# A change to a kernel

A Trainium2 kernel in Tile for eight cores. Each change is traced through the code before it is run; then its result is given, and at the end why.

## The inputs

From the reference program:

~~~python
kernel_name = 'mk_cond_seq_d2_seqx_r2_972a48'
~~~

The reference program's inputs, by name, type and shape, before any split over the cores:

~~~text
x: bfloat16 [8, 512, 512]
cond_256: bfloat16 [8, 128]
L0_cond_attn_gamma_w: bfloat16 [512, 128]
L0_cond_attn_beta_w: bfloat16 [512, 128]
L0_cond_W_q: bfloat16 [512, 512]
L0_cond_W_k: bfloat16 [512, 512]
L0_cond_W_v: bfloat16 [512, 512]
L0_cond_W_o: bfloat16 [512, 512]
L0_cond_attn_alpha_w: bfloat16 [512, 128]
L0_cond_ffn_gamma_w: bfloat16 [512, 128]
L0_cond_ffn_beta_w: bfloat16 [512, 128]
L0_cond_gate_w: bfloat16 [2048, 512]
L0_cond_hidden_w: bfloat16 [2048, 512]
L0_cond_out_w: bfloat16 [512, 2048]
L0_cond_out_b: bfloat16 [512]
L0_cond_ffn_alpha_w: bfloat16 [512, 128]
L1_cond_norm_w: bfloat16 [512, 128]
L1_cond_up_w: bfloat16 [4096, 512]
L1_cond_down_w: bfloat16 [512, 2048]
~~~

## The kernel

This version passes the check below.

~~~python
from concourse import mybir
import concourse.bass as bass
from concourse.masks import make_identity
AF = mybir.ActivationFunctionType
ALU = mybir.AluOpType
AX = mybir.AxisListType
ET = mybir.EngineType
BF = mybir.dt.bfloat16
F16 = mybir.dt.float16
F32 = mybir.dt.float32
def input_shard_spec():
    return {
        "x": (("core_a", "core_b", "hbm"), None, None),
        "cond_256": (("core_a", "core_b", "hbm"), None),
    }
def kernel(tc, ins, outs):
    nc = tc.nc
    P = 128
    SC = float((16 / 512) ** 0.5)
    x = ins["x"]
    cond = ins["cond_256"]
    out = outs[0]
    from contextlib import ExitStack
    with ExitStack() as es:
        wp = es.enter_context(tc.sbuf_pool(name="wp", bufs=1))
        sp = es.enter_context(tc.sbuf_pool(name="sp", bufs=1))
        rp = es.enter_context(tc.sbuf_pool(name="rp", bufs=2))
        pp = es.enter_context(tc.sbuf_pool(name="pp", bufs=3))
        ps_s = es.enter_context(tc.psum_pool(name="ps_s", bufs=3))
        ps_o = es.enter_context(tc.psum_pool(name="ps_o", bufs=1))
        ps_t = es.enter_context(tc.psum_pool(name="ps_t", bufs=1))
        ps_m = es.enter_context(tc.psum_pool(name="ps_m", bufs=3))
        es.enter_context(tc.manual_schedule(engines={ET.SP}))
        xs = sp.tile([P, 4, 512], BF, name="xs")
        tT = sp.tile([P, 1], BF, name="tT")
        nc.scalar.dma_start(out=xs[:], in_=x[0].rearrange("(t p) d -> p t d", p=P))
        nc.scalar.dma_start(out=tT[:], in_=cond.rearrange("b c -> c b"))
        outb = sp.tile([P, 512], BF, name="outb")
        modw = {}
        def load_mod(key):
            t = sp.tile([P, 512], BF, tag="modw", bufs=4, name="mw_" + key)
            nc.sync.dma_start_transpose(out=t[:].rearrange("p (a r) -> p a r", a=1), in_=ins[key][:, :])
            modw[key] = t
        load_mod("L0_cond_attn_gamma_w")
        load_mod("L0_cond_attn_beta_w")
        def wtile(key, rows):
            return wp.tile([P, 4, rows], BF, name="w_" + key)
        wA = wp.tile([P, 4, 4, 512], BF, tag="wA", name="wA")
        WqT, WkT, WvT, WoT = (wA[:, i] for i in range(4))
        gT = wtile("gate", 2048)
        hT_w = wtile("hid", 2048)
        upT = wtile("up", 4096)
        outT = wp.tile([P, 16, 512], BF, name="w_out")
        dnT = wp.tile([P, 16, 512], BF, name="w_dn")
        nc.sync.dma_start_transpose(out=WqT, in_=ins["L0_cond_W_q"][:, :])
        nc.sync.dma_start_transpose(out=WkT, in_=ins["L0_cond_W_k"][:, :])
        nc.sync.dma_start_transpose(out=WvT, in_=ins["L0_cond_W_v"][:, :])
        nc.sync.dma_start_transpose(out=WoT, in_=ins["L0_cond_W_o"][:, :])
        load_mod("L0_cond_attn_alpha_w")
        def thunk_rows(dst, key, r0, n):
            def f():
                nc.sync.dma_start_transpose(out=dst[:, :, r0:r0 + n], in_=ins[key][r0:r0 + n, :])
            return f
        def thunk_cols(dst, key, c0, n):
            def f():
                nc.sync.dma_start_transpose(out=dst[:, c0:c0 + n, :], in_=ins[key][:, c0 * 128:(c0 + n) * 128])
            return f
        queue = []
        queue.append(lambda: [load_mod(k) for k in ("L0_cond_ffn_gamma_w", "L0_cond_ffn_beta_w", "L0_cond_ffn_alpha_w", "L1_cond_norm_w")])
        for i in range(4):
            queue.append(thunk_rows(gT, "L0_cond_gate_w", i * 512, 512))
            queue.append(thunk_rows(hT_w, "L0_cond_hidden_w", i * 512, 512))
        for i in range(4):
            queue.append(thunk_cols(outT, "L0_cond_out_w", i * 4, 4))
        for i in range(8):
            queue.append(thunk_rows(upT, "L1_cond_up_w", (i // 2) * 512 + (i % 2) * 2048, 512))
        for i in range(4):
            queue.append(thunk_cols(dnT, "L1_cond_down_w", i * 4, 4))
        def pop(n):
            for _ in range(n):
                if queue:
                    queue.pop(0)()
        ident = sp.tile([P, P], F16, name="ident")
        make_identity(nc, ident[:])
        mhalf = sp.tile([P, 4], F32, name="mhalf")
        nc.gpsimd.memset(mhalf[:], -0.5)
        ones_f = sp.tile([P, P], F32, name="ones_f")
        nc.gpsimd.memset(ones_f[:], 1.0)
        m1536 = sp.tile([P, 1], F32, name="m1536")
        nc.gpsimd.memset(m1536[:], -1536.0)
        trep = sp.tile([P, P], BF, name="trep")
        nc.vector.tensor_scalar(out=trep[:], in0=ones_f[:], scalar1=tT[:, 0:1], scalar2=None, op0=ALU.mult)
        nc.gpsimd.dma_start(out=outb[:], in_=ins["L0_cond_out_b"].rearrange("(a d) -> a d", a=1).broadcast_to([P, 512]))
        cv = sp.tile([P, 20], F32, name="cv")
        def modvec(i, key):
            pc = ps_m.tile([P, 512], F32, tag="mm", name="pc")
            for c in range(4):
                nc.tensor.matmul(pc[:, c:c + 1], lhsT=modw[key][:, c * 128:(c + 1) * 128], rhs=tT[:, 0:1], start=True, stop=True)
            if i == 4:
                nc.vector.tensor_scalar(out=cv[:, 16:20], in0=pc[:, 0:4], scalar1=1.0, scalar2=None, op0=ALU.add)
            else:
                nc.vector.tensor_copy(cv[:, 4 * i:4 * i + 4], pc[:, 0:4])
        def alphavec(key, name):
            a = sp.tile([P, 512], F32, name=name)
            pc = ps_m.tile([P, 512], F32, tag="mm", name="pca")
            nc.tensor.matmul(pc[:], lhsT=trep[:], rhs=modw[key][:], start=True, stop=True)
            nc.scalar.copy(a[:], pc[:])
            return a
        def rstd_of(src, name):
            junk = rp.tile([P, 512], BF, tag="junk", name="junk")
            ss = rp.tile([P, 2], F32, tag="ss", bufs=4, name="ss")
            nc.scalar.activation(out=junk[:], in_=src, func=AF.Square, accum_out=ss[:, 0:1])
            nc.gpsimd.tensor_scalar(out=ss[:, 1:2], in0=ss[:, 0:1], scalar1=1.0 / 512, scalar2=1e-6, op0=ALU.mult, op1=ALU.add)
            rs = rp.tile([P, 1], F32, tag="rs", bufs=4, name="rs")
            nc.gpsimd.tensor_tensor(out=rs[:], in0=ss[:, 1:2], in1=mhalf[:, 0:1], op=ALU.pow)
            return rs
        def norm_T(src_of, tiles, dst, col0, gcol, bcol):
            n = len(tiles)
            for i, t in enumerate(tiles):
                rs = rstd_of(src_of(t), "n")
                xn = rp.tile([P, 512], F16, tag="xn", name="xn")
                nc.vector.tensor_scalar(out=xn[:], in0=src_of(t), scalar1=rs[:, 0:1], scalar2=None, op0=ALU.mult)
                pt = ps_t.tile([P, 4, 128], F16, tag="pt", name="pt")
                for c in range(4):
                    nc.tensor.transpose(out=pt[:, c, :], in_=xn[:, c * 128:(c + 1) * 128], identity=ident[:])
                for c in range(4):
                    o = dst[:, c, col0 + i * 128:col0 + (i + 1) * 128]
                    if bcol is None:
                        nc.scalar.activation(out=o, in_=pt[:, c, :], func=AF.Copy, scale=cv[:, gcol + c:gcol + c + 1])
                    else:
                        nc.scalar.activation(out=o, in_=pt[:, c, :], func=AF.Identity, scale=cv[:, gcol + c:gcol + c + 1], bias=cv[:, bcol + c:bcol + c + 1])
        modvec(0, "L0_cond_attn_gamma_w")
        modvec(1, "L0_cond_attn_beta_w")
        h1T = sp.tile([P, 4, 512], F16, tag="hT", name="h1T")
        norm_T(lambda t: xs[:, t, :], range(4), h1T, 0, 0, 4)
        QT = sp.tile([P, 4, 512], F16, name="QT")
        KT = sp.tile([P, 4, 512], F16, name="KT")
        V = sp.tile([P, 4, 512], F16, tag="V", name="V")
        def proj_q(g):
            p = ps_m.tile([P, 512], F32, tag="mm", name="pq")
            for c in range(4):
                nc.tensor.matmul(p[:], lhsT=WqT[:, c, g * 128:(g + 1) * 128], rhs=h1T[:, c, :], start=c == 0, stop=c == 3)
            nc.scalar.activation(out=QT[:, g, :], in_=p[:], func=AF.Copy, scale=SC)
        def proj_k(g):
            p = ps_m.tile([P, 512], F32, tag="mm", name="pk")
            for c in range(4):
                nc.tensor.matmul(p[:], lhsT=WkT[:, c, g * 128:(g + 1) * 128], rhs=h1T[:, c, :], start=c == 0, stop=c == 3)
            nc.scalar.copy(KT[:, g, :], p[:])
        def proj_v(t):
            p = ps_m.tile([P, 512], F32, tag="mm", name="pv")
            for c in range(4):
                nc.tensor.matmul(p[:], lhsT=h1T[:, c, t * 128:(t + 1) * 128], rhs=WvT[:, c, :], start=c == 0, stop=c == 3)
            nc.vector.tensor_copy(V[:, t, :], p[:])
        x1 = sp.tile([P, 4, 512], F32, name="x1")
        x2 = x1
        h2T = sp.tile([P, 4, 512], F16, name="h2T")
        woF = sp.tile([P, 4, 512], F16, name="woF")
        def attn_group(qt, g, rsum):
            nm = rp.tile([P, 4], F32, tag="nm", bufs=4, name="nm")
            pr = pp.tile([P, 4, 512], F16, tag="pr", name="pr")
            for j in range(4):
                s = ps_s.tile([P, 512], F32, tag="s", name="s")
                nc.tensor.matmul(s[:], lhsT=QT[32 * j:32 * j + 32, g, qt * 128:(qt + 1) * 128], rhs=KT[32 * j:32 * j + 32, g, :], start=True, stop=True)
                nc.vector.tensor_reduce(out=nm[:, j:j + 1], in_=s[:], axis=AX.X, op=ALU.max, negate=True)
                nc.scalar.activation(out=pr[:, j, :], in_=s[:], func=AF.Exp, bias=nm[:, j:j + 1], scale=1.0, accum_out=rsum[:, 4 * g + j:4 * g + j + 1])
            pT = pp.tile([P, 16, 128], F16, tag="pT", name="pT")
            nc.sync.dma_start_transpose(out=pT[:], in_=pr[:].rearrange("p a b -> p (a b)"))
            return pT
        def av_group(po, g, pT):
            for j in range(4):
                h = 4 * g + j
                for kt in range(4):
                    nc.tensor.matmul(po[:, h * 32:(h + 1) * 32], lhsT=pT[:, j * 4 + kt, :], rhs=V[:, kt, h * 32:(h + 1) * 32], start=kt == 0, stop=kt == 3)
        def attn_finish(qt, po, rsum):
            rec = rp.tile([P, 16], F32, tag="rec", name="rec")
            nc.vector.reciprocal(rec[:], rsum[:])
            o = rp.tile([P, 512], F16, tag="xn", name="osb")
            nc.vector.tensor_tensor(out=o[:].rearrange("p (h d) -> p h d", h=16), in0=po[:].rearrange("p (h d) -> p h d", h=16),
                                    in1=rec[:].rearrange("p (h a) -> p h a", a=1).broadcast_to([P, 16, 32]), op=ALU.mult)
            pt = ps_t.tile([P, 4, 128], F16, tag="pt", name="pto")
            for c in range(4):
                nc.tensor.transpose(out=pt[:, c, :], in_=o[:, c * 128:(c + 1) * 128], identity=ident[:])
            oT = rp.tile([P, 4, 128], F16, tag="oT", name="oT")
            nc.scalar.copy(oT[:], pt[:])
            py = ps_m.tile([P, 512], F32, tag="mm", name="py")
            for c in range(4):
                nc.tensor.matmul(py[:], lhsT=oT[:, c, :], rhs=woF[:, c, :], start=c == 0, stop=c == 3)
            nc.vector.tensor_tensor(out=x1[:, qt, :], in0=py[:], in1=xs[:, qt, :], op=ALU.add)
        for g in range(4):
            proj_q(g)
            proj_k(g)
        for t in range(4):
            proj_v(t)
        pop(1)
        for qt in range(4):
            rsum = rp.tile([P, 16], F32, tag="rsum", name="rsum")
            po = ps_o.tile([P, 512], F32, tag="po", name="po")
            for g in range(4):
                pT = attn_group(qt, g, rsum)
                av_group(po, g, pT)
                pop(1 if qt < 3 else 2)
            if qt == 0:
                a_bc = alphavec("L0_cond_attn_alpha_w", "a_bc")
                for c in range(4):
                    nc.gpsimd.tensor_tensor(out=woF[:, c, :], in0=WoT[:, c, :], in1=a_bc[:], op=ALU.mult)
                f_bc = alphavec("L0_cond_ffn_alpha_w", "f_bc")
                modvec(2, "L0_cond_ffn_gamma_w")
                modvec(3, "L0_cond_ffn_beta_w")
                modvec(4, "L1_cond_norm_w")
            attn_finish(qt, po, rsum)
            norm_T(lambda t: x1[:, t, :], [qt], h2T, qt * 128, 8, 12)
        pop(100)
        fb = sp.tile([P, 512], F32, name="fb")
        nc.gpsimd.tensor_tensor(out=fb[:], in0=outb[:], in1=f_bc[:], op=ALU.mult)
        for c in range(16):
            nc.gpsimd.tensor_tensor(out=outT[:, c, :].bitcast(F16), in0=outT[:, c, :], in1=f_bc[:], op=ALU.mult)
        gtall = wp.tile([P, 2, 16, 256], BF, tag="wA", name="gtall")
        def ffn(half):
            t0 = half * 256
            gt = gtall[:, half]
            for fc in range(8):
                pg = ps_m.tile([P, 2, 256], F32, tag="mm", name="pg")
                ph = ps_m.tile([P, 2, 256], F32, tag="mm", name="ph")
                for k in range(2):
                    f = (fc * 2 + k) * 128
                    for c in range(4):
                        nc.tensor.matmul(pg[:, k, :], lhsT=gT[:, c, f:f + 128], rhs=h2T[:, c, t0:t0 + 256], start=c == 0, stop=c == 3)
                sil = rp.tile([P, 2, 256], F32, tag="sil", name="sil")
                nc.scalar.activation(out=sil[:], in_=pg[:], func=AF.Silu)
                for k in range(2):
                    f = (fc * 2 + k) * 128
                    for c in range(4):
                        nc.tensor.matmul(ph[:, k, :], lhsT=hT_w[:, c, f:f + 128], rhs=h2T[:, c, t0:t0 + 256], start=c == 0, stop=c == 3)
                nc.vector.tensor_tensor(out=gt[:, fc * 2:fc * 2 + 2, :], in0=ph[:], in1=sil[:], op=ALU.mult)
            for i in range(2):
                t = half * 2 + i
                xb = rp.tile([P, 512], F32, tag="xb", name="xb")
                nc.gpsimd.tensor_tensor(out=xb[:], in0=x1[:, t, :], in1=fb[:], op=ALU.add)
                py = ps_m.tile([P, 512], F32, tag="mm", name="pf")
                for f in range(16):
                    nc.tensor.matmul(py[:], lhsT=gt[:, f, i * 128:(i + 1) * 128], rhs=outT[:, f, :].bitcast(F16), start=f == 0, stop=f == 15)
                nc.vector.tensor_tensor(out=x2[:, t, :], in0=py[:], in1=xb[:], op=ALU.add)
        ffn(0)
        ffn(1)
        ab = sp.tile([P, 8], F32, name="ab")
        for i in range(8):
            jb = rp.tile([P, 1024], BF, tag="jb", bufs=1, name="jb")
            nc.scalar.activation(out=jb[:], in_=dnT[:, 2 * i:2 * i + 2, :].rearrange("p a b -> p (a b)"), func=AF.Abs, accum_out=ab[:, i:i + 1])
        asum = sp.tile([P, 1], F32, name="asum")
        nc.vector.tensor_reduce(out=asum[:], in_=ab[:], axis=AX.X, op=ALU.add)
        pws = ps_m.tile([P, 512], F32, tag="mm", name="pws")
        nc.tensor.matmul(pws[:, 0:1], lhsT=ones_f[:], rhs=asum[:], start=True, stop=True)
        wm = sp.tile([P, 1], F32, name="wm")
        nc.vector.tensor_scalar(out=wm[:], in0=pws[:, 0:1], scalar1=1.0 / (512 * 2048), scalar2=1e-5, op0=ALU.mult, op1=ALU.max)
        ws = sp.tile([P, 1], F32, name="ws")
        nc.vector.reciprocal(ws[:], wm[:])
        for i in range(8):
            wa = rp.tile([P, 1024], F16, tag="wa", bufs=1, name="wa")
            src = dnT[:, 2 * i:2 * i + 2, :].rearrange("p a b -> p (a b)")
            dst = src
            nc.gpsimd.tensor_scalar(out=wa[:], in0=src, scalar1=ws[:, 0:1], scalar2=1536.0, op0=ALU.mult, op1=ALU.add)
            nc.gpsimd.tensor_scalar(out=wa[:], in0=wa[:], scalar1=1535.0, scalar2=1537.0, op0=ALU.max, op1=ALU.min)
            nc.gpsimd.tensor_scalar(out=dst, in0=wa[:], scalar1=-1536.0, scalar2=None, op0=ALU.add)
        h3T = sp.tile([P, 4, 512], F16, tag="hT", name="h3T")
        mine = sp.tile([P, 4, 512], BF, tag="V", name="mine")
        def l1(t):
            norm_T(lambda tt: x2[:, tt, :], [t], h3T, t * 128, 16, None)
            hb = pp.tile([P, 2048], BF, tag="pr", name="hb")
            am = rp.tile([P, 4], F32, tag="am", name="am")
            am4 = rp.tile([P, 4], F32, tag="am4", name="am4")
            for s in range(4):
                pg = ps_m.tile([P, 512], F32, tag="mm", name="pgl")
                for c in range(4):
                    nc.tensor.matmul(pg[:], lhsT=h3T[:, c, t * 128:(t + 1) * 128], rhs=upT[:, c, 2048 + s * 512:2048 + (s + 1) * 512], start=c == 0, stop=c == 3)
                ge = rp.tile([P, 512], F32, tag="sil", name="ge")
                nc.scalar.activation(out=ge[:], in_=pg[:], func=AF.Gelu)
                pv = ps_m.tile([P, 512], F32, tag="mm", name="pvl")
                for c in range(4):
                    nc.tensor.matmul(pv[:], lhsT=h3T[:, c, t * 128:(t + 1) * 128], rhs=upT[:, c, s * 512:(s + 1) * 512], start=c == 0, stop=c == 3)
                nc.vector.tensor_tensor(out=hb[:, s * 512:(s + 1) * 512], in0=pv[:], in1=ge[:], op=ALU.mult)
                nc.vector.tensor_reduce(out=am4[:, s:s + 1], in_=hb[:, s * 512:(s + 1) * 512], axis=AX.X, op=ALU.max, apply_absolute_value=True)
            nc.vector.tensor_reduce(out=am[:, 0:1], in_=am4[:], axis=AX.X, op=ALU.max)
            nc.vector.tensor_scalar(out=am[:, 1:2], in0=am[:, 0:1], scalar1=1e-5, scalar2=1.0 / 127, op0=ALU.max, op1=ALU.mult)
            nc.vector.reciprocal(am[:, 2:3], am[:, 1:2])
            nc.vector.tensor_tensor(out=am[:, 3:4], in0=am[:, 1:2], in1=wm[:], op=ALU.mult)
            hq = hb[:].bitcast(F16)
            nc.vector.tensor_scalar(out=hq, in0=hb[:], scalar1=am[:, 2:3], scalar2=1536.0, op0=ALU.mult, op1=ALU.add)
            hqT = pp.tile([P, 16, 128], BF, tag="pT", name="hqT")
            for q in range(4):
                pt = ps_t.tile([P, 4, 128], F16, tag="pt", name="ptq")
                for k in range(4):
                    nc.tensor.transpose(out=pt[:, k, :], in_=hq[:, (4 * q + k) * 128:(4 * q + k + 1) * 128], identity=ident[:])
                nc.scalar.activation(out=hqT[:, 4 * q:4 * q + 4, :], in_=pt[:], func=AF.Identity, bias=m1536[:, 0:1], scale=1.0)
            py = ps_m.tile([P, 512], F32, tag="mm", name="pd")
            for f in range(16):
                nc.tensor.matmul(py[:], lhsT=hqT[:, f, :], rhs=dnT[:, f, :], start=f == 0, stop=f == 15)
            nc.vector.scalar_tensor_tensor(out=mine[:, t, :], in0=py[:], scalar=am[:, 3:4], in1=x2[:, t, :], op0=ALU.mult, op1=ALU.add)
        for t in range(4):
            l1(t)
        every = [(gT if t < 2 else hT_w)[:, 2 * (t % 2):2 * (t % 2) + 2, :].rearrange("p a (b d) -> p (a b) d", d=512) for t in range(4)]
        with tc.collective(replica_groups=[list(range(8))], shared_outs=every, sems=4) as cc:
            sems = cc.sems
            for t in range(4):
                cc.remote_dma_broadcast_einops(every[t], mine[:, t, :], remote_sem=sems[t], repeat="R p f -> S p R f")
            for t in range(4):
                cc.wait_inc(sems[t], 16, acquire=[every[t]])
        for t in range(4):
            nc.sync.dma_start(out=out[:, t * 128:(t + 1) * 128, :].rearrange("r p d -> p r d"), in_=every[t])
~~~

## The check

Each version is built for the chip and then run in the instruction-level simulator with its race detector on. The run must end, and the outputs must be finite and agree with the reference within bounds. A version can fail by a data race, a semaphore race, a deadlock, NaN or inf, wrong values, a read of memory that it has not written, or a refusal by the build. The simulator fills memory that was never written with NaN and refuses most reads of bytes that still belong to an earlier tile. Tile gives a tile its slot at its first write; tiles of one tag take their slots in the order in which the code first writes them, while other ready work may be reordered; a deadlock over slots is found when the kernel is built.

## Change 1, to the kernel above

~~~diff
--- before.py
+++ after.py
@@ -33,12 +33,12 @@
         es.enter_context(tc.manual_schedule(engines={ET.SP}))
         xs = sp.tile([P, 4, 512], BF, name="xs")
         tT = sp.tile([P, 1], BF, name="tT")
-        nc.scalar.dma_start(out=xs[:], in_=x[0].rearrange("(t p) d -> p t d", p=P))
         nc.scalar.dma_start(out=tT[:], in_=cond.rearrange("b c -> c b"))
+        nc.sync.dma_start(out=xs[:], in_=x[0].rearrange("(t p) d -> p t d", p=P))
         outb = sp.tile([P, 512], BF, name="outb")
         modw = {}
         def load_mod(key):
-            t = sp.tile([P, 512], BF, tag="modw", bufs=4, name="mw_" + key)
+            t = sp.tile([P, 512], BF, name="mw_" + key)
             nc.sync.dma_start_transpose(out=t[:].rearrange("p (a r) -> p a r", a=1), in_=ins[key][:, :])
             modw[key] = t
         load_mod("L0_cond_attn_gamma_w")
@@ -55,8 +55,6 @@
         nc.sync.dma_start_transpose(out=WqT, in_=ins["L0_cond_W_q"][:, :])
         nc.sync.dma_start_transpose(out=WkT, in_=ins["L0_cond_W_k"][:, :])
         nc.sync.dma_start_transpose(out=WvT, in_=ins["L0_cond_W_v"][:, :])
-        nc.sync.dma_start_transpose(out=WoT, in_=ins["L0_cond_W_o"][:, :])
-        load_mod("L0_cond_attn_alpha_w")
         def thunk_rows(dst, key, r0, n):
             def f():
                 nc.sync.dma_start_transpose(out=dst[:, :, r0:r0 + n], in_=ins[key][r0:r0 + n, :])
@@ -66,16 +64,26 @@
                 nc.sync.dma_start_transpose(out=dst[:, c0:c0 + n, :], in_=ins[key][:, c0 * 128:(c0 + n) * 128])
             return f
         queue = []
-        queue.append(lambda: [load_mod(k) for k in ("L0_cond_ffn_gamma_w", "L0_cond_ffn_beta_w", "L0_cond_ffn_alpha_w", "L1_cond_norm_w")])
+        def thunk_mod(*keys):
+            return lambda: [load_mod(k) for k in keys]
+        queue.append(thunk_mod("L0_cond_attn_alpha_w"))
+        queue.append(lambda: nc.sync.dma_start_transpose(out=WoT, in_=ins["L0_cond_W_o"][:, :]))
+        queue.append(thunk_rows(gT, "L0_cond_gate_w", 0, 512))
+        queue.append(thunk_rows(hT_w, "L0_cond_hidden_w", 0, 512))
+        queue.append(thunk_mod("L0_cond_ffn_gamma_w", "L0_cond_ffn_beta_w"))
+        queue.append(thunk_rows(gT, "L0_cond_gate_w", 512, 512))
+        queue.append(thunk_rows(hT_w, "L0_cond_hidden_w", 512, 512))
+        for k in range(1, 2):
+            queue.append(thunk_rows(gT, "L0_cond_gate_w", k * 1024, 1024))
+            queue.append(thunk_rows(hT_w, "L0_cond_hidden_w", k * 1024, 1024))
+        queue.append(thunk_mod("L0_cond_ffn_alpha_w", "L1_cond_norm_w"))
+        queue.append(thunk_cols(outT, "L0_cond_out_w", 0, 8))
+        queue.append(thunk_cols(outT, "L0_cond_out_w", 8, 8))
+        for i in range(2):
+            queue.append(thunk_cols(dnT, "L1_cond_down_w", i * 8, 8))
         for i in range(4):
-            queue.append(thunk_rows(gT, "L0_cond_gate_w", i * 512, 512))
-            queue.append(thunk_rows(hT_w, "L0_cond_hidden_w", i * 512, 512))
-        for i in range(4):
-            queue.append(thunk_cols(outT, "L0_cond_out_w", i * 4, 4))
-        for i in range(8):
-            queue.append(thunk_rows(upT, "L1_cond_up_w", (i // 2) * 512 + (i % 2) * 2048, 512))
-        for i in range(4):
-            queue.append(thunk_cols(dnT, "L1_cond_down_w", i * 4, 4))
+            queue.append(thunk_rows(upT, "L1_cond_up_w", 2048 + i * 512, 512))
+            queue.append(thunk_rows(upT, "L1_cond_up_w", i * 512, 512))
         def pop(n):
             for _ in range(n):
                 if queue:
@@ -106,33 +114,48 @@
             nc.tensor.matmul(pc[:], lhsT=trep[:], rhs=modw[key][:], start=True, stop=True)
             nc.scalar.copy(a[:], pc[:])
             return a
-        def rstd_of(src, name):
+        def rstd_of(src, eng):
             junk = rp.tile([P, 512], BF, tag="junk", name="junk")
             ss = rp.tile([P, 2], F32, tag="ss", bufs=4, name="ss")
-            nc.scalar.activation(out=junk[:], in_=src, func=AF.Square, accum_out=ss[:, 0:1])
+            if eng == 0:
+                nc.scalar.activation(out=junk[:], in_=src, func=AF.Square, accum_out=ss[:, 0:1])
+            else:
+                nc.vector.tensor_tensor_reduce(out=junk[:], in0=src, in1=src, scale=1.0, scalar=0.0, op0=ALU.mult, op1=ALU.add, accum_out=ss[:, 0:1])
             nc.gpsimd.tensor_scalar(out=ss[:, 1:2], in0=ss[:, 0:1], scalar1=1.0 / 512, scalar2=1e-6, op0=ALU.mult, op1=ALU.add)
             rs = rp.tile([P, 1], F32, tag="rs", bufs=4, name="rs")
             nc.gpsimd.tensor_tensor(out=rs[:], in0=ss[:, 1:2], in1=mhalf[:, 0:1], op=ALU.pow)
             return rs
-        def norm_T(src_of, tiles, dst, col0, gcol, bcol):
-            n = len(tiles)
-            for i, t in enumerate(tiles):
-                rs = rstd_of(src_of(t), "n")
-                xn = rp.tile([P, 512], F16, tag="xn", name="xn")
-                nc.vector.tensor_scalar(out=xn[:], in0=src_of(t), scalar1=rs[:, 0:1], scalar2=None, op0=ALU.mult)
-                pt = ps_t.tile([P, 4, 128], F16, tag="pt", name="pt")
-                for c in range(4):
-                    nc.tensor.transpose(out=pt[:, c, :], in_=xn[:, c * 128:(c + 1) * 128], identity=ident[:])
-                for c in range(4):
-                    o = dst[:, c, col0 + i * 128:col0 + (i + 1) * 128]
-                    if bcol is None:
-                        nc.scalar.activation(out=o, in_=pt[:, c, :], func=AF.Copy, scale=cv[:, gcol + c:gcol + c + 1])
-                    else:
-                        nc.scalar.activation(out=o, in_=pt[:, c, :], func=AF.Identity, scale=cv[:, gcol + c:gcol + c + 1], bias=cv[:, bcol + c:bcol + c + 1])
+        def norm_T(src, t, dst, gcol, bcol, eng=0):
+            rs = rstd_of(src, eng)
+            xn = rp.tile([P, 512], F16, tag="xn", name="xn")
+            nc.vector.tensor_scalar(out=xn[:], in0=src, scalar1=rs[:, 0:1], scalar2=None, op0=ALU.mult)
+            pt = ps_t.tile([P, 4, 128], F16, tag="pt", name="pt")
+            for c in range(4):
+                nc.tensor.transpose(out=pt[:, c, :], in_=xn[:, c * 128:(c + 1) * 128], identity=ident[:])
+            raw = rp.tile([P, 4, 128], F16, tag="raw", name="raw")
+            nc.scalar.copy(raw[:], pt[:])
+            for c in range(4):
+                o = dst[:, c, t * 128:(t + 1) * 128]
+                if bcol is None:
+                    nc.gpsimd.tensor_scalar(out=o, in0=raw[:, c, :], scalar1=cv[:, gcol + c:gcol + c + 1], scalar2=None, op0=ALU.mult)
+                else:
+                    nc.gpsimd.tensor_scalar(out=o, in0=raw[:, c, :], scalar1=cv[:, gcol + c:gcol + c + 1], scalar2=cv[:, bcol + c:bcol + c + 1], op0=ALU.mult, op1=ALU.add)
         modvec(0, "L0_cond_attn_gamma_w")
         modvec(1, "L0_cond_attn_beta_w")
         h1T = sp.tile([P, 4, 512], F16, tag="hT", name="h1T")
-        norm_T(lambda t: xs[:, t, :], range(4), h1T, 0, 0, 4)
+        xn0 = sp.tile([P, 4, 512], F16, tag="V", name="xn0")
+        for t in range(4):
+            rs = rstd_of(xs[:, t, :], t % 2)
+            nc.vector.tensor_scalar(out=xn0[:, t, :], in0=xs[:, t, :], scalar1=rs[:, 0:1], scalar2=None, op0=ALU.mult)
+        for c in range(4):
+            pt = (ps_m if c < 3 else ps_t).tile([P, 4, 128], F16, tag="mm" if c < 3 else "pt", name="pt0")
+            for t in range(4):
+                nc.tensor.transpose(out=pt[:, t, :], in_=xn0[:, t, c * 128:(c + 1) * 128], identity=ident[:])
+            src = pt[:].rearrange("p a b -> p (a b)")
+            if c % 2 == 0:
+                nc.scalar.activation(out=h1T[:, c, :], in_=src, func=AF.Identity, scale=cv[:, c:c + 1], bias=cv[:, 4 + c:5 + c])
+            else:
+                nc.vector.tensor_scalar(out=h1T[:, c, :], in0=src, scalar1=cv[:, c:c + 1], scalar2=cv[:, 4 + c:5 + c], op0=ALU.mult, op1=ALU.add)
         QT = sp.tile([P, 4, 512], F16, name="QT")
         KT = sp.tile([P, 4, 512], F16, name="KT")
         V = sp.tile([P, 4, 512], F16, tag="V", name="V")
@@ -150,7 +173,7 @@
             p = ps_m.tile([P, 512], F32, tag="mm", name="pv")
             for c in range(4):
                 nc.tensor.matmul(p[:], lhsT=h1T[:, c, t * 128:(t + 1) * 128], rhs=WvT[:, c, :], start=c == 0, stop=c == 3)
-            nc.vector.tensor_copy(V[:, t, :], p[:])
+            nc.scalar.copy(V[:, t, :], p[:])
         x1 = sp.tile([P, 4, 512], F32, name="x1")
         x2 = x1
         h2T = sp.tile([P, 4, 512], F16, name="h2T")
@@ -186,62 +209,76 @@
             for c in range(4):
                 nc.tensor.matmul(py[:], lhsT=oT[:, c, :], rhs=woF[:, c, :], start=c == 0, stop=c == 3)
             nc.vector.tensor_tensor(out=x1[:, qt, :], in0=py[:], in1=xs[:, qt, :], op=ALU.add)
-        for g in range(4):
-            proj_q(g)
-            proj_k(g)
-        for t in range(4):
-            proj_v(t)
-        pop(1)
-        for qt in range(4):
+        a_bc = []
+        f_bc = []
+        fb = sp.tile([P, 512], F32, name="fb")
+        def attn_tile(qt, npop):
             rsum = rp.tile([P, 16], F32, tag="rsum", name="rsum")
             po = ps_o.tile([P, 512], F32, tag="po", name="po")
+            pTs = []
             for g in range(4):
-                pT = attn_group(qt, g, rsum)
-                av_group(po, g, pT)
-                pop(1 if qt < 3 else 2)
+                if qt == 0:
+                    proj_q(g)
+                    proj_k(g)
+                pTs.append(attn_group(qt, g, rsum))
+                pop(npop[g])
+                if qt == 0:
+                    proj_v(g)
+                if g == 1 and qt == 0:
+                    a_bc.append(alphavec("L0_cond_attn_alpha_w", "a_bc"))
+                    for c in range(4):
+                        nc.gpsimd.tensor_tensor(out=woF[:, c, :], in0=WoT[:, c, :], in1=a_bc[0][:], op=ALU.mult)
+                if qt > 0:
+                    av_group(po, g, pTs[g])
             if qt == 0:
-                a_bc = alphavec("L0_cond_attn_alpha_w", "a_bc")
-                for c in range(4):
-                    nc.gpsimd.tensor_tensor(out=woF[:, c, :], in0=WoT[:, c, :], in1=a_bc[:], op=ALU.mult)
-                f_bc = alphavec("L0_cond_ffn_alpha_w", "f_bc")
+                for g in range(4):
+                    av_group(po, g, pTs[g])
                 modvec(2, "L0_cond_ffn_gamma_w")
                 modvec(3, "L0_cond_ffn_beta_w")
+            if qt == 1:
+                f_bc.append(alphavec("L0_cond_ffn_alpha_w", "f_bc"))
                 modvec(4, "L1_cond_norm_w")
+                nc.gpsimd.tensor_tensor(out=fb[:], in0=outb[:], in1=f_bc[0][:], op=ALU.mult)
+                nc.gpsimd.tensor_scalar(out=f_bc[0][:], in0=f_bc[0][:], scalar1=0.5, scalar2=None, op0=ALU.mult)
+                for c in range(16):
+                    nc.gpsimd.tensor_tensor(out=outT[:, c, :].bitcast(F16), in0=outT[:, c, :], in1=f_bc[0][:], op=ALU.mult)
             attn_finish(qt, po, rsum)
-            norm_T(lambda t: x1[:, t, :], [qt], h2T, qt * 128, 8, 12)
+            norm_T(x1[:, qt, :], qt, h2T, 8, 12)
+        gtall = wp.tile([P, 4, 16, 128], BF, tag="wA", name="gtall")
+        def ffn(t):
+            t0 = t * 128
+            gt = gtall[:, t]
+            for fc in range(4):
+                pg = ps_m.tile([P, 4, 128], F32, tag="mm", name="pg")
+                ph = ps_m.tile([P, 4, 128], F32, tag="mm", name="ph")
+                for k in range(4):
+                    f = (fc * 4 + k) * 128
+                    for c in range(4):
+                        nc.tensor.matmul(pg[:, k, :], lhsT=gT[:, c, f:f + 128], rhs=h2T[:, c, t0:t0 + 128], start=c == 0, stop=c == 3)
+                th = rp.tile([P, 4, 128], F32, tag="sil", name="th")
+                nc.scalar.activation(out=th[:], in_=pg[:], func=AF.Tanh, scale=0.5)
+                nc.vector.scalar_tensor_tensor(out=th[:], in0=th[:], scalar=1.0, in1=pg[:], op0=ALU.add, op1=ALU.mult)
+                for k in range(4):
+                    f = (fc * 4 + k) * 128
+                    for c in range(4):
+                        nc.tensor.matmul(ph[:, k, :], lhsT=hT_w[:, c, f:f + 128], rhs=h2T[:, c, t0:t0 + 128], start=c == 0, stop=c == 3)
+                nc.vector.tensor_tensor(out=gt[:, fc * 4:fc * 4 + 4, :], in0=ph[:], in1=th[:], op=ALU.mult)
+            xb = rp.tile([P, 512], F32, tag="xb", bufs=1, name="xb")
+            nc.gpsimd.tensor_tensor(out=xb[:], in0=x1[:, t, :], in1=fb[:], op=ALU.add)
+            py = ps_m.tile([P, 512], F32, tag="mm", name="pf")
+            for f in range(16):
+                nc.tensor.matmul(py[:], lhsT=gt[:, f, :], rhs=outT[:, f, :].bitcast(F16), start=f == 0, stop=f == 15)
+            nc.vector.tensor_tensor(out=x2[:, t, :], in0=py[:], in1=xb[:], op=ALU.add)
+        pop(3)
+        attn_tile(0, (1, 1, 1, 1))
+        attn_tile(1, (1, 1, 1, 1))
+        ffn(0)
+        attn_tile(2, (1, 1, 1, 1))
+        ffn(1)
+        attn_tile(3, (1, 2, 2, 2))
         pop(100)
-        fb = sp.tile([P, 512], F32, name="fb")
-        nc.gpsimd.tensor_tensor(out=fb[:], in0=outb[:], in1=f_bc[:], op=ALU.mult)
-        for c in range(16):
-            nc.gpsimd.tensor_tensor(out=outT[:, c, :].bitcast(F16), in0=outT[:, c, :], in1=f_bc[:], op=ALU.mult)
-        gtall = wp.tile([P, 2, 16, 256], BF, tag="wA", name="gtall")
-        def ffn(half):
-            t0 = half * 256
-            gt = gtall[:, half]
-            for fc in range(8):
-                pg = ps_m.tile([P, 2, 256], F32, tag="mm", name="pg")
-                ph = ps_m.tile([P, 2, 256], F32, tag="mm", name="ph")
-                for k in range(2):
-                    f = (fc * 2 + k) * 128
-                    for c in range(4):
-                        nc.tensor.matmul(pg[:, k, :], lhsT=gT[:, c, f:f + 128], rhs=h2T[:, c, t0:t0 + 256], start=c == 0, stop=c == 3)
-                sil = rp.tile([P, 2, 256], F32, tag="sil", name="sil")
-                nc.scalar.activation(out=sil[:], in_=pg[:], func=AF.Silu)
-                for k in range(2):
-                    f = (fc * 2 + k) * 128
-                    for c in range(4):
-                        nc.tensor.matmul(ph[:, k, :], lhsT=hT_w[:, c, f:f + 128], rhs=h2T[:, c, t0:t0 + 256], start=c == 0, stop=c == 3)
-                nc.vector.tensor_tensor(out=gt[:, fc * 2:fc * 2 + 2, :], in0=ph[:], in1=sil[:], op=ALU.mult)
-            for i in range(2):
-                t = half * 2 + i
-                xb = rp.tile([P, 512], F32, tag="xb", name="xb")
-                nc.gpsimd.tensor_tensor(out=xb[:], in0=x1[:, t, :], in1=fb[:], op=ALU.add)
-                py = ps_m.tile([P, 512], F32, tag="mm", name="pf")
-                for f in range(16):
-                    nc.tensor.matmul(py[:], lhsT=gt[:, f, i * 128:(i + 1) * 128], rhs=outT[:, f, :].bitcast(F16), start=f == 0, stop=f == 15)
-                nc.vector.tensor_tensor(out=x2[:, t, :], in0=py[:], in1=xb[:], op=ALU.add)
-        ffn(0)
-        ffn(1)
+        ffn(2)
+        ffn(3)
         ab = sp.tile([P, 8], F32, name="ab")
         for i in range(8):
             jb = rp.tile([P, 1024], BF, tag="jb", bufs=1, name="jb")
@@ -257,14 +294,13 @@
         for i in range(8):
             wa = rp.tile([P, 1024], F16, tag="wa", bufs=1, name="wa")
             src = dnT[:, 2 * i:2 * i + 2, :].rearrange("p a b -> p (a b)")
-            dst = src
-            nc.gpsimd.tensor_scalar(out=wa[:], in0=src, scalar1=ws[:, 0:1], scalar2=1536.0, op0=ALU.mult, op1=ALU.add)
-            nc.gpsimd.tensor_scalar(out=wa[:], in0=wa[:], scalar1=1535.0, scalar2=1537.0, op0=ALU.max, op1=ALU.min)
-            nc.gpsimd.tensor_scalar(out=dst, in0=wa[:], scalar1=-1536.0, scalar2=None, op0=ALU.add)
+            nc.vector.tensor_scalar(out=wa[:], in0=src, scalar1=ws[:, 0:1], scalar2=1536.0, op0=ALU.mult, op1=ALU.add)
+            nc.vector.tensor_scalar(out=wa[:], in0=wa[:], scalar1=1535.0, scalar2=1537.0, op0=ALU.max, op1=ALU.min)
+            nc.vector.tensor_scalar(out=src, in0=wa[:], scalar1=-1536.0, scalar2=None, op0=ALU.add)
         h3T = sp.tile([P, 4, 512], F16, tag="hT", name="h3T")
         mine = sp.tile([P, 4, 512], BF, tag="V", name="mine")
         def l1(t):
-            norm_T(lambda tt: x2[:, tt, :], [t], h3T, t * 128, 16, None)
+            norm_T(x2[:, t, :], t, h3T, 16, None)
             hb = pp.tile([P, 2048], BF, tag="pr", name="hb")
             am = rp.tile([P, 4], F32, tag="am", name="am")
             am4 = rp.tile([P, 4], F32, tag="am4", name="am4")
~~~

### Trace

1. Hunks in order.
 - `xs` load moves to SP. `modw` loses its shared tag and `bufs=4`, so each key gets its own tile.
 - The `WoT` and attn-alpha loads move into `queue`, which is rebuilt with larger pieces and a new order.
 - `rstd_of` gets a VectorE form.
 - `norm_T` handles one tile, evacuates through a new `raw` (rp) and applies scale and bias on GpSimd.
 - The first norm uses `xn0` (tag `V`) and four `pt0` tiles (three in `mm`, one in `pt`).
 - `proj_v` evacuates on ScalarE.
 - The attention loop becomes `attn_tile`, with `fb` and the `outT` scaling moved into `qt == 1`.
 - `gtall` becomes [P,4,16,128]; `ffn` works on 128 rows, with tanh in place of Silu and `xb` at one buffer.
 - The driver interleaves `attn_tile` and `ffn`. The `dnT` quantization moves to VectorE. `l1` uses the new `norm_T`.

2. Space, bytes per partition.
 - wp: 16384 × 5 + 32768 = 114688.
 - sp: xs 4096, outb 1024, seven modw 7168, ident 256, ones_f 512, trep 256, a_bc and f_bc 4096, hT/QT/KT/V 16384, x1 8192, h2T and woF 8192, fb 2048, small tiles about 320; total 52544.
 - rp: junk, xn, oT, raw 2048 each; sil 4096; xb, jb, wa 2048 each; small tiles 768; total 19200.
 - pp: 3 × 4096 × 2 = 24576.
 - The sum is 211008. The Trainium skill's page on SBUF gives about 208 KiB usable, 212992. It fits by about 1,800 bytes. PSUM stays at 3+1+1+3 = 8 banks.

3. First norm. Is `xn0` overwritten by `V` too early? `V` is first written by `proj_v(0)`, after all sixteen transposes of `xn0` in the code; the one slot of tag `V` passes on only when those end. `pt0` is F16, 1 KiB, in a 2 KiB bank; ScalarE and VectorE read it. `cv` columns 0:8 come from `modvec(0)` and `modvec(1)` just before. Closed.

4. New operands. The GpSimd `tensor_scalar` in `norm_T` reads `raw` and `cv`, both SBUF, so the ban on GpSimd touching PSUM is kept. In `ffn`, `in0=th[:]` is SBUF and `in1=pg[:]` PSUM: one PSUM tensor input. `tensor_tensor_reduce` has both inputs equal to `src`, in SBUF and in the same quadrant.

5. Four `pT` in `qt == 0` with three buffers: does the fourth transpose wait for ever? `pTs.append(attn_group(qt, g, rsum))` runs for g = 0..3 before `av_group(po, 0, pTs[0])`. The fourth `pT` needs the release of the first, thus `av_group` 0. That needs `pT` 0 and all of `V`, including `proj_v(3)`, which rests on `WvT` and `h1T`. All the SP loads concerned stand before the fourth transpose in SP's order. The PE work may be moved ahead of it, since only SP is scheduled manually. No cycle follows.

6. `wA` reuse. `gtall` is first written in `ffn(0)`. The last reads of `wA` are `woF` at `g == 1` and `proj_v(3)`, both in `attn_tile(0)`. Closed.

7. Queue indices, counted in full: 0 attn alpha; 1 `WoT`; 2 gT 0:512; 3 hT_w 0:512; 4 ffn gamma and beta; 5 gT 512; 6 hT_w 512; then `range(1, 2)` gives one trip, 7 gT 1024:2048 and 8 hT_w 1024:2048; 9 ffn alpha and L1 norm; 10 outT 0:8; 11 outT 8:16; 12, 13 dnT; 14..21 upT.

8. Pops. `pop(3)` takes 0, 1, 2. `attn_tile(0, (1, 1, 1, 1))` takes 3, 4, 5, 6. `attn_tile(1, (1, 1, 1, 1))` takes 7, 8, 9, 10. `attn_tile(2, ...)` begins at 11.
 - `alphavec("L0_cond_attn_alpha_w")` and `WoT` need 0 and 1: present.
 - `modvec(2)` and `modvec(3)` need 4: present.
 - `alphavec("L0_cond_ffn_alpha_w")` and `modvec(4)` need 9: present.
 - `ffn(0)` reads all of gT and hT_w, index 8 at the latest: present.

9. Is all of `outT` loaded for the scaling in `qt == 1`? The loop `for c in range(16): nc.gpsimd.tensor_tensor(out=outT[:, c, :].bitcast(F16), in0=outT[:, c, :], ...)` runs after the g loop of `attn_tile(1)`. For c = 0 and c = 7, index 10 has written the bytes. For c = 8 through c = 15, only `thunk_cols(outT, "L0_cond_out_w", 8, 8)`, index 11, writes them, and it is not called until g = 0 of `attn_tile(2)`. No other line writes `outT[:, 8:16]`, and `outT` has its own slot, so no older tile's data lies there. GpSimd reads 8 × 512 elements never written.

10. Could the order save it? Tracked dependencies follow code order. At the time of the multiply no write of c = 8..15 has been traced, so nothing makes it wait; the later DMA is instead ordered behind the multiply, as a write after its read and write.

11. Aftermath. `ffn(0)` stands before index 11 in the code, so `rhs=outT[:, f, :].bitcast(F16)` for f = 8..15 would consume products of the unwritten bytes, which are NaN. Index 11 then puts raw bf16 there, and `ffn(1)` to `ffn(3)` would read it as F16 without alpha or the factor 0.5. Wrong values and NaN are later symptoms.

12. Remaining places. The tanh identity holds: (tanh(g/2)+1)·g is 2·silu(g), and `fb` is taken before `f_bc` is halved. `dnT` and `upT` are complete after `pop(100)`, before their readers. `xb` at one buffer only serializes.

13. Weighing: the space fits narrowly and the `pT` slots can drain, so build and slot faults are not expected. The read of `outT[:, 8:16]` one pop before its load is certain on every schedule and precedes all effects on outputs. The forecast is a read of never-written memory; NaN is the nearest alternative label.

Verdict before the run: it reads memory that it has not written, or goes out of bounds (chance of passing: 3 in 100).

### Result

The version read memory that it had not written, or went out of bounds.

~~~text
concourse.bass_interp.WorkerFailure: Worker process crashed during simulation: 1 (exit code 1), 2 (exit code 1), 3 (exit code 1), 4 (exit code 1), 5 (exit code 1), 6 (exit code 1), 7 (exit code 1), 8 (exit code 1)
Worker 1 raised RuntimeError: Attempt to read data for sbuf tensor w_out_133 (id: 15) accessed memory that's uninitialized
(The other workers' errors are in this exception's `raised`, and on stderr.)
~~~

## Trying a fix

Step 9 found it: "w_out_133" is `outT`, named `w_out`, and worker 1's uninitialized read is the scaling of chunks 8 to 15. One more pop in `attn_tile(1)` puts queue index 11 before that loop; the other queued loads already precede their readers.

~~~diff
--- before.py
+++ after.py
@@ -272,5 +272,5 @@
         pop(3)
         attn_tile(0, (1, 1, 1, 1))
-        attn_tile(1, (1, 1, 1, 1))
+        attn_tile(1, (1, 1, 1, 2))
         ffn(0)
         attn_tile(2, (1, 1, 1, 1))
~~~

`attn_tile(1)` now takes indices 7 to 11, `attn_tile(2)` 12 to 15, and `attn_tile(3)` the remaining six through 21, so both halves of `outT` precede the scaling. No tile or byte is added. The load enters a slot without an older tile, so it brings no slot wait. A small risk remains that the failed read hid a wrong value or a race later on. Chance of passing: 90 in 100.

The patched version passed the check.

The pass confirms the cause: the patch cures the fault, and the unwritten read hid no second fault that the check reports. It was not run on a chip. The patch gives up no part of the change; the load of blocks 8 to 15, and every queue entry after it, is only issued one pop earlier on SP. `attn_tile(3, (1, 2, 2, 2))` now asks for seven pops with six entries left, which the guard `if queue:` makes harmless.

## Why change 1 failed

The rule comes from the code: a thunk issues its DMA only when it is popped, and a read's tracked dependency can only point to a write already traced. So each consumer must stand after the pop of every piece that it reads. The kernel before the change was protected because its scaling stands after the whole attention loop: its four `outT` loads, entries 9 to 12 of its queue, are popped during `qt == 2`.

A run on the chip would go wrong too (not run): whatever SBUF held there would be scaled and used by `ffn(0)`.

The trace in hindsight. The forecast before the run was right. Steps 7 to 9 decided it, and step 10 rightly shows that no reordering helps. Recounting the space sum, the queue and the pops gives the same values. One sentence of step 9 is too wide: "No other line writes `outT[:, 8:16]`" holds only up to the read, since the multiply itself writes these bytes in place, as step 10 says.

The later symptoms in step 11 follow from the same missing pop. The pass of the patched version also settles the doubts on space (step 2) and on the four `pT` over three slots (step 5), since those lines are the same there.

To carry over. When loads sit in a deferred queue and both queue order and pop counts change, number the entries and check that each consumer, looped over its full range, comes after the pop of every piece it reads.
